# Transposes of the gated residual into the PSUM bank that also accumulates the attention output projection, in an AdaLN, mLSTM and mixture-of-experts kernel

A Trainium2 kernel in raw Bass, reviewed for correctness before it was run.

## The reference

~~~python
import numpy as np
import jax
import jax.numpy as jnp
def _softmax(x, axis=-1):
    return jax.nn.softmax(x, axis=axis)
def _gelu(x):
    return jax.nn.gelu(x, approximate=True)
def _silu(x):
    return jax.nn.silu(x)
def _sigmoid(x):
    return jax.nn.sigmoid(x)
def _layernorm(x, axis=-1, eps=1e-05):
    m = jnp.mean(x, axis=axis, keepdims=True)
    v = jnp.var(x, axis=axis, keepdims=True)
    return (x - m) / jnp.sqrt(v + eps)
def _scatter_add(tgt, idx, src, axis=0):
    return tgt.at[idx].add(src)
def _segment_sum(src, seg, n):
    return jax.ops.segment_sum(src, seg, n)
kernel_name = 'mk_adaln_d1_jaxref_r8_9a4510'
def setup_inputs(seed: int=0):
    np.random.seed(seed)
    _w = jnp.asarray
    def _L0_attn_setup():
        import jax, jax.numpy as jnp
        import numpy as np
        D_MODEL = 128
        D_HEAD = 64
        EPS = 1e-06
        def _forward(x, norm_w, Wq, Wk, Wv, wi_w, wi_b, wf_w, wf_b, Wo, bo, Wout):
            B, T, d_model = x.shape
            d = Wq.shape[0]
            scale = 1.0 / jnp.sqrt(jnp.asarray(d, x.dtype))
            normed = x * jax.lax.rsqrt(jnp.mean(x * x, axis=-1, keepdims=True) + EPS) * norm_w
            q = jnp.einsum('btm,dm->btd', normed, Wq) * scale
            k = jnp.einsum('btm,dm->btd', normed, Wk) * scale
            v = jnp.einsum('btm,dm->btd', normed, Wv)
            zi = jnp.einsum('btm,m->bt', normed, wi_w[0]) + wi_b[0]
            zf = jnp.einsum('btm,m->bt', normed, wf_w[0]) + wf_b[0]
            o = jax.nn.sigmoid(jnp.einsum('btm,dm->btd', normed, Wo) + bo)
            qT = jnp.moveaxis(q, 1, 0)
            kT = jnp.moveaxis(k, 1, 0)
            vT = jnp.moveaxis(v, 1, 0)
            ziT = jnp.moveaxis(zi, 1, 0)
            zfT = jnp.moveaxis(zf, 1, 0)
            oT = jnp.moveaxis(o, 1, 0)
            C0 = jnp.zeros((B, d, d), x.dtype)
            n0 = jnp.zeros((B, d), x.dtype)
            m0 = jnp.full((B,), -jnp.inf, x.dtype)
            def step(carry, inp):
                C, n, m = carry
                q_t, k_t, v_t, zi_t, zf_t, o_t = inp
                m_t = jnp.maximum(zf_t + m, zi_t)
                i_p = jnp.exp(zi_t - m_t)
                f_p = jnp.exp(zf_t + m - m_t)
                C_t = f_p[:, None, None] * C + i_p[:, None, None] * (v_t[:, :, None] * k_t[:, None, :])
                n_t = f_p[:, None] * n + i_p[:, None] * k_t
                Cq = jnp.einsum('bij,bj->bi', C_t, q_t)
                denom = jnp.maximum(jnp.abs(jnp.sum(n_t * q_t, axis=-1, keepdims=True)), 1.0)
                h = o_t * Cq / denom
                return ((C_t, n_t, m_t), h)
            (C_f, n_f, m_f), hT = jax.lax.scan(step, (C0, n0, m0), (qT, kT, vT, ziT, zfT, oT))
            h = jnp.moveaxis(hT, 0, 1)
            out = x + jnp.einsum('btd,md->btm', h, Wout)
            return out
        key = jax.random.key(seed)
        ks = jax.random.split(key, 12)
        s = 0.02
        B, T = (8, 256)
        return {'x': jax.random.normal(ks[0], (B, T, D_MODEL), dtype=jnp.float32), 'norm_w': jnp.ones((D_MODEL,), dtype=jnp.float32), 'Wq': jax.random.normal(ks[1], (D_HEAD, D_MODEL), dtype=jnp.float32) * s, 'Wk': jax.random.normal(ks[2], (D_HEAD, D_MODEL), dtype=jnp.float32) * s, 'Wv': jax.random.normal(ks[3], (D_HEAD, D_MODEL), dtype=jnp.float32) * s, 'wi_w': jax.random.normal(ks[4], (1, D_MODEL), dtype=jnp.float32) * s, 'wi_b': jnp.zeros((1,), dtype=jnp.float32), 'wf_w': jax.random.normal(ks[5], (1, D_MODEL), dtype=jnp.float32) * s, 'wf_b': jnp.zeros((1,), dtype=jnp.float32), 'Wo': jax.random.normal(ks[6], (D_HEAD, D_MODEL), dtype=jnp.float32) * s, 'bo': jnp.zeros((D_HEAD,), dtype=jnp.float32), 'Wout': jax.random.normal(ks[7], (D_MODEL, D_HEAD), dtype=jnp.float32) * s}
    _L0_attn_in = _L0_attn_setup()
    def _L0_ffn_setup():
        import jax, jax.numpy as jnp
        import numpy as np
        HIDDEN = 128
        NUM_EXPERTS = 8
        TOP_K = 2
        B, S = (4, 128)
        key = jax.random.key(seed)
        ks = jax.random.split(key, 8)
        H, E = (HIDDEN, NUM_EXPERTS)
        sc = lambda fan_in: 1.0 / np.sqrt(fan_in)
        x = jax.random.normal(ks[0], (B, S, H), dtype=jnp.float32)
        Wr = jax.random.uniform(ks[1], (H, E), minval=-sc(H), maxval=sc(H), dtype=jnp.float32)
        br = jax.random.uniform(ks[2], (E,), minval=-sc(H), maxval=sc(H), dtype=jnp.float32)
        W1 = jax.random.uniform(ks[3], (E, H, 2 * H), minval=-sc(H), maxval=sc(H), dtype=jnp.float32)
        b1 = jax.random.uniform(ks[4], (E, 2 * H), minval=-sc(H), maxval=sc(H), dtype=jnp.float32)
        W2 = jax.random.uniform(ks[5], (E, 2 * H, H), minval=-sc(2 * H), maxval=sc(2 * H), dtype=jnp.float32)
        b2 = jax.random.uniform(ks[6], (E, H), minval=-sc(2 * H), maxval=sc(2 * H), dtype=jnp.float32)
        return {'x': x, 'Wr': Wr, 'br': br, 'W1': W1, 'b1': b1, 'W2': W2, 'b2': b2}
    _L0_ffn_in = _L0_ffn_setup()
    _L0_c = _w((lambda *s: np.random.randn(*s).astype(np.float32) * 0.05)(8, 128))
    _L0_wmod = _w((lambda *s: np.random.randn(*s).astype(np.float32) * 0.05)(128, 6 * 128) * 128 ** (-0.5))
    _d = {'L0_attn_x': _L0_attn_in['x'], 'L0_attn_norm_w': _L0_attn_in['norm_w'], 'L0_attn_Wq': _L0_attn_in['Wq'], 'L0_attn_Wk': _L0_attn_in['Wk'], 'L0_attn_Wv': _L0_attn_in['Wv'], 'L0_attn_wi_w': _L0_attn_in['wi_w'], 'L0_attn_wi_b': _L0_attn_in['wi_b'], 'L0_attn_wf_w': _L0_attn_in['wf_w'], 'L0_attn_wf_b': _L0_attn_in['wf_b'], 'L0_attn_Wo': _L0_attn_in['Wo'], 'L0_attn_bo': _L0_attn_in['bo'], 'L0_attn_Wout': _L0_attn_in['Wout'], 'L0_ffn_Wr': _L0_ffn_in['Wr'], 'L0_ffn_br': _L0_ffn_in['br'], 'L0_ffn_W1': _L0_ffn_in['W1'], 'L0_ffn_b1': _L0_ffn_in['b1'], 'L0_ffn_W2': _L0_ffn_in['W2'], 'L0_ffn_b2': _L0_ffn_in['b2'], 'L0_c': _L0_c, 'L0_wmod': _L0_wmod}
    _x0 = _d['L0_attn_x']
    _d['L0_attn_x'] = jax.random.normal(jax.random.fold_in(jax.random.key(seed), 1), (8, 512, 128), dtype=_x0.dtype)
    del _x0
    return _d
def reference(L0_attn_x, L0_attn_norm_w, L0_attn_Wq, L0_attn_Wk, L0_attn_Wv, L0_attn_wi_w, L0_attn_wi_b, L0_attn_wf_w, L0_attn_wf_b, L0_attn_Wo, L0_attn_bo, L0_attn_Wout, L0_ffn_Wr, L0_ffn_br, L0_ffn_W1, L0_ffn_b1, L0_ffn_W2, L0_ffn_b2, L0_c, L0_wmod):
    def _L0_attn_ref(x, norm_w, Wq, Wk, Wv, wi_w, wi_b, wf_w, wf_b, Wo, bo, Wout):
        import jax, jax.numpy as jnp
        import numpy as np
        D_MODEL = 128
        D_HEAD = 64
        EPS = 1e-06
        def _forward(x, norm_w, Wq, Wk, Wv, wi_w, wi_b, wf_w, wf_b, Wo, bo, Wout):
            B, T, d_model = x.shape
            d = Wq.shape[0]
            scale = 1.0 / jnp.sqrt(jnp.asarray(d, x.dtype))
            normed = x * jax.lax.rsqrt(jnp.mean(x * x, axis=-1, keepdims=True) + EPS) * norm_w
            q = jnp.einsum('btm,dm->btd', normed, Wq) * scale
            k = jnp.einsum('btm,dm->btd', normed, Wk) * scale
            v = jnp.einsum('btm,dm->btd', normed, Wv)
            zi = jnp.einsum('btm,m->bt', normed, wi_w[0]) + wi_b[0]
            zf = jnp.einsum('btm,m->bt', normed, wf_w[0]) + wf_b[0]
            o = jax.nn.sigmoid(jnp.einsum('btm,dm->btd', normed, Wo) + bo)
            qT = jnp.moveaxis(q, 1, 0)
            kT = jnp.moveaxis(k, 1, 0)
            vT = jnp.moveaxis(v, 1, 0)
            ziT = jnp.moveaxis(zi, 1, 0)
            zfT = jnp.moveaxis(zf, 1, 0)
            oT = jnp.moveaxis(o, 1, 0)
            C0 = jnp.zeros((B, d, d), x.dtype)
            n0 = jnp.zeros((B, d), x.dtype)
            m0 = jnp.full((B,), -jnp.inf, x.dtype)
            def step(carry, inp):
                C, n, m = carry
                q_t, k_t, v_t, zi_t, zf_t, o_t = inp
                m_t = jnp.maximum(zf_t + m, zi_t)
                i_p = jnp.exp(zi_t - m_t)
                f_p = jnp.exp(zf_t + m - m_t)
                C_t = f_p[:, None, None] * C + i_p[:, None, None] * (v_t[:, :, None] * k_t[:, None, :])
                n_t = f_p[:, None] * n + i_p[:, None] * k_t
                Cq = jnp.einsum('bij,bj->bi', C_t, q_t)
                denom = jnp.maximum(jnp.abs(jnp.sum(n_t * q_t, axis=-1, keepdims=True)), 1.0)
                h = o_t * Cq / denom
                return ((C_t, n_t, m_t), h)
            (C_f, n_f, m_f), hT = jax.lax.scan(step, (C0, n0, m0), (qT, kT, vT, ziT, zfT, oT))
            h = jnp.moveaxis(hT, 0, 1)
            out = x + jnp.einsum('btd,md->btm', h, Wout)
            return out
        return _forward(x, norm_w, Wq, Wk, Wv, wi_w, wi_b, wf_w, wf_b, Wo, bo, Wout)
    def _L0_ffn_ref(x, Wr, br, W1, b1, W2, b2):
        import jax, jax.numpy as jnp
        import numpy as np
        HIDDEN = 128
        NUM_EXPERTS = 8
        TOP_K = 2
        B, S = (4, 128)
        B_, S_, H = x.shape
        xf = x.reshape(-1, H)
        logits = xf @ Wr + br
        topk_w, topk_idx = jax.lax.top_k(logits, TOP_K)
        topk_w = jax.nn.softmax(topk_w, axis=-1)
        gate = jnp.sum(jax.nn.one_hot(topk_idx, NUM_EXPERTS, dtype=xf.dtype) * topk_w[..., None], axis=1)
        h = jax.nn.relu(jnp.einsum('th,ehf->etf', xf, W1) + b1[:, None, :])
        y = jnp.einsum('etf,efh->eth', h, W2) + b2[:, None, :]
        out = jnp.einsum('te,eth->th', gate, y)
        return out.reshape(B_, S_, H)
    x = L0_attn_x
    mod = (_silu(L0_c) @ L0_wmod).reshape(L0_c.shape[0], 6, 1, -1)
    sa, ca, ga, sb, cb, gb = (mod[:, 0], mod[:, 1], mod[:, 2], mod[:, 3], mod[:, 4], mod[:, 5])
    ga = (2 * (ga >= 0) - 1) * jnp.maximum(jnp.abs(ga), 0.25)
    gb = (2 * (gb >= 0) - 1) * jnp.maximum(jnp.abs(gb), 0.25)
    h = _layernorm(x, axis=-1) * (1 + ca) + sa
    x = x + ga * _L0_attn_ref(h, L0_attn_norm_w, L0_attn_Wq, L0_attn_Wk, L0_attn_Wv, L0_attn_wi_w, L0_attn_wi_b, L0_attn_wf_w, L0_attn_wf_b, L0_attn_Wo, L0_attn_bo, L0_attn_Wout)
    h = _layernorm(x, axis=-1) * (1 + cb) + sb
    x = x + gb * _L0_ffn_ref(h, L0_ffn_Wr, L0_ffn_br, L0_ffn_W1, L0_ffn_b1, L0_ffn_W2, L0_ffn_b2)
    return x
_drawn_inputs = setup_inputs
def setup_inputs(seed=0):
    import zlib
    import numpy as np
    out = dict(_drawn_inputs(seed))
    spreads = {'L0_attn_norm_w': (1.0, 0.6), 'L0_attn_bo': (0.0, 0.8)}
    factors = {'L0_attn_Wq': 8.0,
     'L0_attn_Wk': 8.0,
     'L0_attn_Wv': 8.0,
     'L0_attn_wi_w': 8.0,
     'L0_attn_wf_w': 8.0,
     'L0_attn_Wo': 8.0,
     'L0_attn_Wout': 8.0,
     'L0_ffn_br': 5.638,
     'L0_ffn_b1': 8.0,
     'L0_ffn_b2': 8.0}
    for name, (base, spread) in spreads.items():
        noise = np.random.default_rng([zlib.crc32(name.encode()), seed]).standard_normal(out[name].shape)
        drawn = base * np.exp(spread * noise) if base else spread * noise
        out[name] = jnp.asarray(drawn.astype(out[name].dtype))
    for name, factor in factors.items():
        out[name] = (out[name] * factor).astype(out[name].dtype)
    return out
~~~

## The kernel before

This version gave wrong values:

~~~text
output 0 (8, 512, 128): relative error 2.024e-01 (under 2e-2 is asked for); farthest at (7, 263, 23): 4.1102294921875 for 2.9116249084472656
~~~

Parts that the change does not touch are left out, as marked.

~~~python
import concourse.bass as bass
from concourse import mybir
from contextlib import ExitStack
def adaln_mlstm_moe_kernel(
    nc: bass.Bass,
    x_in: bass.AP,
    norm_w: bass.AP,
    Wq: bass.AP,
    Wk: bass.AP,
    Wv: bass.AP,
    wi_w: bass.AP,
    wi_b: bass.AP,
    wf_w: bass.AP,
    wf_b: bass.AP,
    Wo: bass.AP,
    bo: bass.AP,
    Wout: bass.AP,
    Wr: bass.AP,
    br: bass.AP,
    W1: bass.AP,
    b1: bass.AP,
    W2: bass.AP,
# ... lines 23 to 26 left out
):
# ... lines 28 to 30 left out
    ALU = mybir.AluOpType
    ACT = mybir.ActivationFunctionType
    P = 128
    B, T, D = x_in.shape
    DH = Wq.shape[0]
    E = Wr.shape[1]
    FF = W1.shape[2]
    NT = T // P
    NU = FF // P
    N = E * NU
    LAG = 3
    NMOD = wmod.shape[1] // D
    LN_EPS, RMS_EPS = 1e-5, 1e-6
    SCALE = float(DH) ** -0.5
    FAR = 1e30
    NZ = DH + 2
    NVO = NZ + DH
    NS = DH + 1
    LO = 32
    GK = LO + E
    R_C, R_B1, R_WI, R_WF, R_NORM, R_END = 0, B, B + E * NU, B + E * NU + 1, B + E * NU + 2, B + E * NU + 3
    WIDTH = [T - P * j for j in range(NT)]
    START = [sum(WIDTH[:j]) for j in range(NT)]
    NW = sum(WIDTH)
    CONSTS = 8 + E
    POOL_STEPS = (1, 8, 9, 10, 11, 12, 13, 14, 15)
    ctx = ExitStack()
    with ctx:
        def sb(name, shape, dt=fp32):
            return ctx.enter_context(nc.sbuf_tensor(name, shape, dt))
        def sem(name):
            return ctx.enter_context(nc.semaphore(name))
        ident = sb("ident", [P, P])
        ones = sb("ones", [P, P])
        tri = sb("tri", [P, P])
# ... lines 66 to 109 left out
        hT = sb("hT", [D, T])
        h_ga = sb("h_ga", [D, T])
        sq = sb("sq", [D, T])
        ms_eps = sb("ms_eps", [P, NT])
# ... lines 114 to 150 left out
        bank = [ctx.enter_context(nc.psum_tensor(f"bank{k}", [P, 512], fp32)) for k in range(8)]
        up_bank, gate_bank, y_bank = bank[0:2], bank[2:4], bank[4]
        bA, bB, bC = bank[5], bank[6], bank[7]
        s_small = sem("s_small")
        s_wqko = sem("s_wqko")
# ... lines 156 to 272 left out
        def last_turns(body):
            body(B - 3, True, True, False, lambda n: True)
            body(B - 2, True, False, False, lambda n: True)
            body(B - 1, False, False, False, lambda n: n < N)
        @block.sync
        def _(sp):
# ... lines 279 to 305 left out
        def _(pool):
            g = nc.gpsimd
            pool.dma_start(vo_raw[0:DH, :], Wv).then_inc(s_wvo, 16)
            pool.dma_start(vo_raw[DH:2 * DH, :], Wo).then_inc(s_wvo, 16)
            g.memset(ident[:, :], 0.0).then_inc(s_pool, 1)
            g.memset(tri[:, :], 1.0).then_inc(s_pool, 1)
            g.memset(far[:, :], 0.0).then_inc(s_pool, 1)
            g.memset(minus_half[:, :], -0.5).then_inc(s_const, 1)
            g.memset(qz[0:DH, :].bitcast(fp32), 0.0).then_inc(s_const, 1)
            pool.wait_ge(s_pool, 3)
            g.affine_select(out=ident[:, :], in_=ident[:, :], compare_op=ALU.not_equal, fill=1.0, base=0,
                            pattern=[[-1, P]], channel_multiplier=1).then_inc(s_const, 1)
            g.memset(ones[:, :], 1.0).then_inc(s_const, 1)
# ... lines 319 to 326 left out
            pool.wait_ge(s_const, CONSTS)
            def norm(k, b, first=False):
                wait_apart(pool, s_mv[k], b + 1)
                g.tensor_scalar(var_eps[k][:, :], mv[k][:, :, 1], LN_EPS, None, ALU.add).then_inc(s_ve[k], 1)
# ... lines 331 to 363 left out
            g.affine_select(out=sel, in_=sel, compare_op=ALU.not_equal, fill=1.0, base=-LO,
                            pattern=[[-1, E], [0, P]], channel_multiplier=1).then_inc(s_sel0, 1)
            body(-2, False, True, True, lambda n: False)
            g.memset(gateT[:, :].bitcast(fp32), 0.0).then_inc(s_sel, 1)
            pool.wait_ge(s_whi, 1)
# ... lines 369 to 376 left out
        def _(act):
# ... lines 378 to 386 left out
            def weights(p, j):
# ... lines 388 to 391 left out
                last.then_inc(s_E, 1)
            def body(b, end, start, ahead, live, weights_hi=False):
                m1, m2 = b + 1, b + 2
                for t in range(LAG, N + LAG):
# ... lines 396 to 400 left out
                    if t == 10 and end:
                        a.activation(row(h2_hi, m1), bC[:, :], ACT.Identity, bias=mods[:, 3, bass.ds(m1, 1)],
                                     scale=mods[:, 4, bass.ds(m1, 1)]).then_inc(s_h2hi, 1)
                    if t == N - 1 and end:
# ... lines 405 to 429 left out
                    if t == 8 and start:
                        a.activation(h_ga[:, :], hT[:, :], ACT.Copy, scale=mods[:, 2, bass.ds(m2, 1)]).then_inc(s_hga, 1)
                    if t == 9 and end:
                        act.wait_ge(s_x2T, m1 + 1)
                        a.activation(h2T[:, :], bC[:, :], ACT.Identity, bias=mods[:, 3, bass.ds(m1, 1)],
                                     scale=mods[:, 4, bass.ds(m1, 1)]).then_inc(s_h2, 1)
                    if t == 10 and start:
# ... lines 437 to 447 left out
                if live(N - 1):
                    act.wait_ge(s_dn, b * N + N)
                    a.activation(y_sb[:, :], y_bank[:, :], ACT.Copy, scale=mods[:, 5, bass.ds(b, 1)]).then_inc(s_ysb, 1)
            body(-2, False, True, True, lambda n: False, weights_hi=True)
            body(-1, True, True, True, lambda n: n >= N)
            with act.Fori(0, B - 3) as b:
# ... lines 454 to 456 left out
        def _(dve):
# ... lines 458 to 500 left out
            def row_diag():
                dve.wait_ge(s_dve0, 3)
                v.tensor_tensor(diag_ga[:, :, :], ident[:, :].unsqueeze(1).to_broadcast([P, B, D]),
                                bcast(mods[:, 2, :], D), ALU.mult).then_inc(s_diag, 1)
            def row_weights():
# ... lines 506 to 511 left out
            def b2_parts():
                dve.wait_ge(s_sel0, 3)
                v.tensor_copy(sel_r[:, :, :], sel).then_inc(s_sel, 1)
                v.memset(b2_hi[:, :].bitcast(fp32), 0.0)
                v.memset(b2_lo[:, :].bitcast(fp32), 0.0).then_inc(s_b2z, 1)
                dve.wait_ge(s_b2z, 1)
                dve.wait_ge(s_b2, 32)
                v.tensor_copy(b2_hi[0:E, :], b2_raw[0:E, :])
                v.tensor_copy(b2_hi[LO:LO + E, :], b2_raw[LO:LO + E, :]).then_inc(s_b2h, 1)
                dve.wait_ge(s_b2h, 1)
                v.tensor_tensor(b2_lo[0:E, :], b2_raw[0:E, :], b2_hi[0:E, :].bitcast(fp32), ALU.subtract).then_inc(s_b2l, 1)
            def scores_times_weights(m, j):
                src = (bC[:, 0:T], bA[:, 0:WIDTH[1]], bC[:, 0:WIDTH[2]], bA[:, WIDTH[1]:T])[j]
                dve.wait_ge(s_E, m * NT + (1, 2, 4, 3)[j])
                dve.wait_ge(s_S, m * NT + (1, 3, 4, 3)[j])
                w = ew[:, START[j]:START[j] + WIDTH[j]]
                v.tensor_tensor(w, w, src, ALU.mult).then_inc(s_P, 1)
            def body(b, end, start, ahead, live, first=False):
                m1, m2 = b + 1, b + 2
                def middle(t):
                    if end:
                        if t == 3:
                            dve.wait_ge(s_den, m1 * 2 + 2)
                            v.reciprocal(rden[:, :], den[:, :]).then_inc(s_rd, 1)
                        if t == 6:
                            wait_apart(dve, s_x1, m1 + 1)
                            norm_stats(1, m1)
                        if t == 11:
                            dve.wait_ge(s_lgp, m1 + 1)
                            v.tensor_tensor(lg[:, :, :], bC[:, 0:NT * E].rearrange("p (j e) -> p j e", j=NT),
                                            br_bc[:, :].unsqueeze(1).to_broadcast([P, NT, E]), ALU.add).then_inc(s_lg, 1)
                        if t == 12:
                            dve.wait_ge(s_mx, m1 + 1)
                            v.tensor_tensor(top_d[:, :], mx[:, :, 1], mx[:, :, 0], ALU.subtract).then_inc(s_td, 1)
                            for j in range(NT):
                                last = v.max_index(ix[:, j, :], mx[:, j, :], lg[:, j, :])
                            last.then_inc(s_ix, 1)
                        if t == 13:
                            dve.wait_ge(s_te, m1 + 1)
                            v.tensor_scalar(top_s[:, :], top_e2[:, :], 1.0, None, ALU.add).then_inc(s_ts, 1)
                            dve.wait_ge(s_ix, m1 + 1)
                            v.tensor_tensor(gate_a[:, :, :], iota_b, ix[:, :, 0:1].to_broadcast([P, NT, E]), ALU.is_equal)
                            v.tensor_tensor(gate_b[:, :, :], iota_b, ix[:, :, 1:2].to_broadcast([P, NT, E]), ALU.is_equal)
                    if start:
                        if t == 7:
                            dve.wait_ge(s_qkT, m2 + 1)
                            v.tensor_tensor(kk[0:DH, :], bB[DH:2 * DH, :], kk[DH:2 * DH, :].bitcast(fp32), ALU.subtract)
                            v.tensor_tensor(qq[DH:2 * DH, :], bB[0:DH, :], qq[0:DH, :].bitcast(fp32), ALU.subtract).then_inc(s_kqlo, 1)
                        if t == 8:
                            v.tensor_copy(qz[DH:2 * DH, :], qq[0:DH, :]).then_inc(s_qz, 1)
                        if t == 9:
                            dve.wait_ge(s_rms, m2 + 1)
                            v.tensor_tensor(rms2[:, :], rms[:, :], rms[:, :], ALU.mult).then_inc(s_rms2, 1)
                            v.reciprocal(rms_inv[:, :], rms[:, :])
                            v.tensor_copy(vs[:, :, DH], rms[:, :])
                    if ahead and t == 4:
                        norm_stats(0, b + 3)
                def after(t):
                    if end:
                        if t == 3:
                            dve.wait_ge(s_rd, m1 + 1)
                            v.tensor_tensor(hh[:, :, :], uh[:, :, :], bcast(rden[:, :], DH), ALU.mult).then_inc(s_hh, 1)
                        if t == 5:
                            dve.wait_ge(s_x1p, m1 + 1)
                            v.tensor_tensor(row(x_all, m1), row(x_all, m1), bC[:, :], ALU.add).then_inc(s_x1, 1)
                        if t == 6:
                            norm_aggr(1, m1)
                        if t == 11:
                            wait_apart(dve, s_lg, m1 + 1)
                            for j in range(NT):
                                last = v.max(mx[:, j, :], lg[:, j, :])
                            last.then_inc(s_mx, 1)
                        if t == 13:
                            dve.wait_ge(s_ts, m1 + 1)
                            v.reciprocal(top_g[:, 0, :], top_s[:, :]).then_inc(s_g1, 1)
                    if end and t == 13:
                        dve.wait_ge(s_g1, m1 + 1)
                        v.tensor_tensor(top_g[:, 1, :], top_g[:, 0, :], top_e2[:, :], ALU.mult).then_inc(s_g2, 1)
                        v.tensor_tensor(gate_a[:, :, :], gate_a[:, :, :], bcast(top_g[:, 0, :], E), ALU.mult)
                        dve.wait_ge(s_g2, m1 + 1)
                        v.tensor_tensor(gate_b[:, :, :], gate_b[:, :, :], bcast(top_g[:, 1, :], E), ALU.mult).then_inc(s_gab2, 1)
                        dve.wait_ge(s_gab2, m1 + 1)
                        v.tensor_tensor(gates[:, :, :], gate_a[:, :, :], gate_b[:, :, :], ALU.add).then_inc(s_gates, 1)
                    if start:
                        if t == 7:
                            dve.wait_ge(s_ms, m2 + 1)
                            v.tensor_scalar(ms_eps[:, :], bA[:, 0:NT], RMS_EPS, None, ALU.add).then_inc(s_mse, 1)
                        if t == 9:
                            dve.wait_ge(s_vz, m2 + 1)
                            for j in range(NT):
                                last = v.scalar_tensor_tensor(zo[:, j, :], vzo(j, NZ, NVO), rms[:, j:j + 1],
                                                              bo_bc[:, :], ALU.mult, ALU.add)
                            last.then_inc(s_zo, 1)
                            dve.wait_ge(s_vz, m2 + 1)
                            for j in range(NT):
                                last = v.scalar_tensor_tensor(zg[:, j, :], vzo(j, DH, NZ), rms[:, j:j + 1],
                                                              zb_bc[:, :], ALU.mult, ALU.add)
                            last.then_inc(s_z, 1)
                            wait_apart(dve, s_z, m2 + 1)
                            v.tensor_tensor_scan(zp[:, :], ones[:, 0:NT - 1], zg[:, 0:NT - 1, 1], 0.0, ALU.mult, ALU.add).then_inc(s_zp, 1)
                            dve.wait_ge(s_rms2, m2 + 1)
                            for h in range(2):
                                last = v.tensor_tensor(vs[:, 2 * h:2 * h + 2, 0:DH], vz[h][:, :, 0:DH],
                                                       bcast(rms2[:, 2 * h:2 * h + 2], DH), ALU.mult)
                            last.then_inc(s_v, 1)
                        if t == 11:
                            dve.wait_ge(s_F, m2 + 1)
                            v.tensor_tensor(a_col[:, :], zg[:, :, 0], bA[:, F0:F0 + NT], ALU.subtract).then_inc(s_a, 1)
                        if t == 12:
                            dve.wait_ge(s_aT, m2 + 1)
                            v.tensor_tensor_scan(m_row[0:1, :], bA[0:1, :], neg_row[0:1, :], -3e38, ALU.max, ALU.max).then_inc(s_M, 1)
                        if t == 13:
                            dve.wait_ge(s_Mb, m2 + 1)
                            v.tensor_tensor(mb[:, :, :], bB[:, :].rearrange("p (j t) -> p j t", j=NT),
                                            far[:, :].unsqueeze(1).to_broadcast([P, NT, P]), ALU.add).then_inc(s_mask, 1)
                        if t in (14, 15):
                            scores_times_weights(m2, t - 14)
                        if t == 16:
                            scores_times_weights(m2, 3)
                            scores_times_weights(m2, 2)
                    if ahead and t == 4:
                        if first:
                            dve.wait_ge(s_xn[0], 1)
                        norm_aggr(0, b + 3)
                for t in range(LAG, N + LAG):
                    if live(t):
                        n, k = t % N, t % 4
                        dve.wait_ge(s_gb, b * E + (t // NU + 1))
                        dve.wait_ge(s_hid, b * N + (t + 1))
                        v.tensor_tensor(hg[k][:, :], hid[k][:, :], gate_bank[n // NU % 2][:, :], ALU.mult).then_inc(s_hg, 1)
                    if t == N - 1 and end:
                        dve.wait_ge(s_ghi, m1 + 1)
                        v.tensor_tensor(row(gateT, m1)[LO:LO + E, :], gate_bank[0][0:E, :],
                                        row(gateT, m1)[0:E, :].bitcast(fp32), ALU.subtract).then_inc(s_glo, 1)
                    middle(t)
                    if live(t - 1) and (t - 1) % N not in POOL_STEPS:
                        k = (t - 1) % 4
                        dve.wait_ge(s_hghi, b * N + t)
                        v.tensor_tensor(hg_lo[k][:, :], hg[k][:, :], hg_hi[k][:, :].bitcast(fp32), ALU.subtract).then_inc(s_lo_dve, 1)
                    after(t)
                    if first and t == 6:
                        row_diag()
                    if first and t == 17:
                        row_weights()
                    if first and t == 10:
                        b2_parts()
                if start:
                    dve.wait_ge(s_pv, m2 + 1)
                    v.tensor_tensor(den[:, :], pv[:, :, DH], rms_inv[:, :], ALU.max).then_inc(s_den, 1)
                    dve.wait_ge(s_th, m2 + 1)
                    v.scalar_tensor_tensor(uh[:, :, :], th[:, :, :], 1.0, pv[:, :, 0:DH], ALU.add, ALU.mult)
                    dve.wait_ge(s_den, m2 * 2 + 1)
                    v.scalar_tensor_tensor(den[:, :], pv[:, :, DH], -1.0, den[:, :], ALU.mult, ALU.max).then_inc(s_den, 1)
                if live(N - 1):
                    dve.wait_ge(s_yT, b + 1)
                    v.tensor_tensor(row(x_all, b), row(x_all, b), bC[:, :], ALU.add).then_inc(s_o, 1)
            F0 = 8
            pv = bA[:, 0:NT * NS].rearrange("p (j n) -> p j n", j=NT)
            vz = [k[:, 0:2 * NVO].rearrange("p (j n) -> p j n", j=2) for k in (bA, bB)]
            iota_b = iota_e[:, :].unsqueeze(1).to_broadcast([P, NT, E])
            dve.wait_ge(s_bc, 80)
            dve.wait_ge(s_x_row1, 16)
            body(-2, False, True, True, lambda n: False, first=True)
            dve.wait_ge(s_x_rest, 16)
            body(-1, True, True, True, lambda n: n >= N)
            with dve.Fori(0, B - 3) as b:
                body(b, True, True, True, lambda n: True)
            last_turns(body)
        @block.tensor
        def _(pe):
            t_ = nc.tensor
            pe.wait_ge(s_const, 3)
            pe.wait_ge(s_small, 80)
            t_.transpose(bank[0][:, 0:R_END], small_rows[:, :], ident[0:R_END, 0:R_END]).then_inc(s_colsT, 1)
            pe.wait_ge(s_wqko, 48)
            pe.wait_ge(s_wvo, 32)
            t_.transpose(bank[1][:, 0:2 * DH], qk_raw[:, :], ident[:, :])
            t_.transpose(bank[2][:, 0:2 * DH], vo_raw[:, :], ident[:, :])
            t_.transpose(bank[3][0:DH, 0:D], wout_raw[:, :], ident[:, :]).then_inc(s_wT, 1)
            pe.wait_ge(s_silu, 1)
            pe.wait_ge(s_wmod, 16)
            for m in range(NMOD):
                last = t_.matmul(bank[4][:, m * B:(m + 1) * B], wmod_sb[:, m * D:(m + 1) * D], silu_c[:, :], start=True, stop=True)
            last.then_inc(s_mod, 1)
            pe.wait_ge(s_proj, 1)
            pe.wait_ge(s_const, CONSTS)
            def row_weights(n):
                pe.wait_ge(s_diag, 1)
                t_.matmul(bank[n][:, :], ones[:, :], diag_ga[:, 4 * n:4 * n + 4, :].rearrange("p b d -> p (b d)"),
                          start=True, stop=True).then_inc(s_gab, 1)
            def scores(j, dst):
                t_.matmul(dst, kk[:, j * P:(j + 1) * P], qq[:, j * P:T], start=True, stop=False)
                t_.matmul(dst, kk[:, j * P:(j + 1) * P], qz[:, j * P:T], start=False, stop=True).then_inc(s_S, 1)
            def chain(b, end, start, t):
                m1, m2 = b + 1, b + 2
                if end:
                    if t == 4:
                        pe.wait_ge(s_hga, m1 + 1)
                        pe.wait_ge(s_rd, m1 + 1)
                        for j in range(NT):
                            t_.transpose(bC[:, j * P:(j + 1) * P], h_ga[:, j * P:(j + 1) * P], ident[:, :])
                        wait_apart(pe, s_hh, m1 + 1)
                        for j in range(NT):
                            last = t_.transpose(bB[0:DH, j * P:(j + 1) * P], hh[:, j, :], ident[:, :])
                        last.then_inc(s_hhT, 1)
                    if t == 5:
                        wait_apart(pe, s_hhc, m1 + 1)
                        wg = wout_ga[:, :, :].rearrange("p b d -> p (b d)")[:, bass.ds(m1 * D, D)]
                        for j in range(NT):
                            last = t_.matmul(bC[:, j * P:(j + 1) * P], hhT[:, j * P:(j + 1) * P], wg, start=False, stop=j == NT - 1,
                                             skip_group_check=True)
                        last.then_inc(s_x1p, 1)
                if start:
                    if t == 4:
                        pe.wait_ge(s_xn[0], m2 + 1)
                        if end:
                            pe.wait_ge(s_den, m1 * 2 + 2)
                        for j in range(NT):
                            last = t_.transpose(bA[:, j * P:(j + 1) * P], xn[0][:, j, :], ident[:, :])
                        last.then_inc(s_xT, 1)
                    if t == 6:
                        pe.wait_ge(s_hT, m2 + 1)
                        t_.matmul(bB[:, :], wqk[:, :], hT[:, :], start=True, stop=True).then_inc(s_qk, 1)
                    if t == 7:
                        pe.wait_ge(s_sq, m2 + 1)
                        for j in range(NT):
                            last = t_.matmul(bA[:, j:j + 1], sq[:, j * P:(j + 1) * P], mean_col[:, :], start=True, stop=True)
                        last.then_inc(s_ms, 1)
                if end:
                    if t == 9:
                        pe.wait_ge(s_xn[1], m1 + 1)
                        for j in range(NT):
                            last = t_.transpose(bC[:, j * P:(j + 1) * P], xn[1][:, j, :], ident[:, :])
                        last.then_inc(s_x2T, 1)
                if start:
                    if t == 11:
                        pe.wait_ge(s_v, m2 + 1)
                        pe.wait_ge(s_z, m2 + 1)
                        pe.wait_ge(s_zo, m2 + 1)
                        F = bA[:, F0:F0 + NT]
                        t_.matmul(F, tri[:, :], zg[:, :, 1], start=True, stop=False, skip_group_check=True)
                        pe.wait_ge(s_zp, m2 + 1)
                        t_.matmul(F[:, 1:NT], ones[:, :], zp[:, :], start=False, stop=True, skip_group_check=True).then_inc(s_F, 1)
                    if t == 12:
                        pe.wait_ge(s_a, m2 + 1)
                        for j in range(NT):
                            last = t_.transpose(bA[0:1, j * P:(j + 1) * P], a_col[:, j:j + 1], ident[:, :])
                        last.then_inc(s_aT, 1)
                        if end:
                            pe.wait_ge(s_lg, m1 + 1)
                        pe.wait_ge(s_qz, m2 + 1)
                        scores(0, bC[:, 0:T])
                    if t == 13:
                        pe.wait_ge(s_zo, m2 + 1)
                        pe.wait_ge(s_M, m2 + 1)
                        t_.matmul(bB[:, :], ones[0:1, :], m_row[0:1, :], start=True, stop=True).then_inc(s_Mb, 1)
                    if t == 14:
                        scores(1, bA[:, 0:WIDTH[1]])
                        scores(3, bA[:, WIDTH[1]:T])
                    if t == 16:
                        wait_apart(pe, s_P, m2 * NT + 1)
                        scores(2, bC[:, 0:WIDTH[2]])
                    if t == 18:
                        pe.wait_ge(s_P, m2 * NT + NT)
                        for q in range(NT):
                            for j in range(q + 1):
                                o = START[j] + (q - j) * P
                                last = t_.matmul(bA[:, q * NS:(q + 1) * NS], ew[:, o:o + P], vs[:, j, :], start=j == 0, stop=j == q)
                        last.then_inc(s_pv, 1)
            def keep_busy(n):
                for _ in range(n):
                    t_.matmul(bank[3][:, 0:P], ident[:, :], ones[:, :], start=True, stop=True)
            def body(b, end, start, ahead, live, first=False, opening=False):
                for t in range(LAG, N + LAG):
                    if first or opening and t < N - 1:
                        keep_busy(2)
                    if opening and t == 5:
                        pe.wait_ge(s_wga, 2)
                    if live(t):
                        n = t % N
                        e, u = divmod(n, NU)
                        own = b if t < N else b + 1
                        if opening and t == N:
                            pe.wait_ge(s_wlo, 2)
                            pe.wait_ge(s_h2lo, 1)
                        if t == N and not opening:
                            wait_apart(pe, s_h2lo, own + 1)
                        if not (opening and t < N + 2):
                            pe.wait_ge(s_hid, b * N + (t - 1))
                        w_hi, w_lo = (w[:, e, u * P:(u + 1) * P] for w in (w1_hi, w1_lo))
                        hx, hl, dst = row(h2_hi, own), row(h2_lo, own), up_bank[n % 2][:, :]
                        t_.matmul(dst, w_hi, hx, start=True, stop=False)
                        t_.matmul(dst, w_lo, hx, start=False, stop=False)
                        t_.matmul(dst, w_hi, hl, start=False, stop=True).then_inc(s_up, 1)
                    if t == (N - 2 if opening else N - 1) and end:
                        pe.wait_ge(s_gates, b + 2)
                        if live(N - 1):
                            wait_apart(pe, s_hg, b * N + (N - 2))
                        for k in range(NT):
                            last = t_.transpose(gate_bank[0][0:E, k * P:(k + 1) * P], gates[:, k, :], ident[:, :])
                        last.then_inc(s_gT, 1)
                    if live(t - LAG):
                        n, k = (t - LAG) % N, (t - LAG) % 4
                        e, u = divmod(n, NU)
                        w_hi, w_lo = w2_hi[:, e, u, :], w2_lo[:, e, u, :]
                        pe.wait_ge(s_hghi, b * N + (n + 1))
                        t_.matmul(y_bank[:, :], w_hi, hg_hi[k][:, :], start=n == 0, stop=False)
                        t_.matmul(y_bank[:, :], w_lo, hg_hi[k][:, :], start=False, stop=False)
                        if n == 0:
                            t_.matmul(y_bank[:, :], b2_hi[:, :], row(gateT, b), start=False, stop=False)
                            t_.matmul(y_bank[:, :], b2_lo[:, :], row(gateT, b), start=False, stop=False)
                        if n in POOL_STEPS:
                            pe.wait_ge(s_lo_pool, b * los(N - 1, True) + los(n, True))
                        else:
                            pe.wait_ge(s_lo_dve, b * los(N - 1, False) + los(n, False))
                        t_.matmul(y_bank[:, :], w_hi, hg_lo[k][:, :], start=False, stop=n == N - 1).then_inc(s_dn, 1)
                    if live(t) and t % NU == 0:
                        own, e = (b, t // NU) if t < N else (b + 1, t // NU - E)
                        if t == N:
                            wait_apart(pe, s_glo, own + 1)
                        elif not (opening and t < N + 3):
                            wait_apart(pe, s_hg, b * N + (t - 2))
                        t_.matmul(gate_bank[e % 2][:, :], sel_r[:, e, :], row(gateT, own), start=True, stop=True).then_inc(s_gb, 1)
                    if t == 9 and start:
                        wait_apart(pe, s_kqlo, b + 3)
                        pe.wait_ge(s_mse, b + 3)
                        for j in range(NT):
                            last = t_.matmul(vzo(j, 0, NVO), hT[:, j * P:(j + 1) * P], wvzo[:, :], start=True, stop=True)
                        last.then_inc(s_vz, 1)
                    if t == 11 and end:
                        pe.wait_ge(s_h2hi, b + 2)
                        for j in range(NT):
                            last = t_.matmul(bC[:, j * E:(j + 1) * E], h2T[:, j * P:(j + 1) * P], wr_sb[:, :], start=True, stop=True)
                        last.then_inc(s_lgp, 1)
                    chain(b, end, start, t)
                    if first and t in (8, 10):
                        row_weights((t - 8) // 2)
                if live(N - 1):
                    pe.wait_ge(s_ysb, b + 1)
                    for k in range(NT):
                        last = t_.transpose(bC[:, k * P:(k + 1) * P], y_sb[:, k * P:(k + 1) * P], ident[:, :])
                    last.then_inc(s_yT, 1)
            F0 = 8
            body(-2, False, True, True, lambda n: False, first=True)
            pe.wait_ge(s_bc, 80)
            pe.wait_ge(s_sel, 2)
            pe.wait_ge(s_b2l, 1)
            body(-1, True, True, True, lambda n: n >= N, opening=True)
            with pe.Fori(0, B - 3) as b:
                body(b, True, True, True, lambda n: True)
            last_turns(body)
_INS = ["L0_attn_x", "L0_attn_norm_w", "L0_attn_Wq", "L0_attn_Wk", "L0_attn_Wv", "L0_attn_wi_w", "L0_attn_wi_b",
        "L0_attn_wf_w", "L0_attn_wf_b", "L0_attn_Wo", "L0_attn_bo", "L0_attn_Wout", "L0_ffn_Wr", "L0_ffn_br",
        "L0_ffn_W1", "L0_ffn_b1", "L0_ffn_W2", "L0_ffn_b2", "L0_c", "L0_wmod"]
def kernel(**inputs):
    import numpy as _np
    import concourse.bacc as _bacc
    from concourse import mybir as _mybir
    from concourse.bass_utils import run_bass_kernel_spmd as _run
    nc = _bacc.Bacc("TRN2", target_bir_lowering=False, num_devices=1)
    arrays, args = {}, []
    for name in _INS:
        a = _np.ascontiguousarray(inputs[name])
        arrays[f"in_{name}_dram"] = a
        args.append(nc.dram_tensor(f"in_{name}_dram", a.shape, _mybir.dt.from_np(a.dtype), kind="ExternalInput").ap())
    shape = inputs["L0_attn_x"].shape
    args.append(nc.dram_tensor("out_0_dram", shape, _mybir.dt.float32, kind="ExternalOutput").ap())
    adaln_mlstm_moe_kernel(nc, *args)
    r = _run(nc, [arrays], core_ids=[0])
    return r.results[0]["out_0_dram"]
~~~

## The change

After the mLSTM block, the kernel forms `x + ga*(h + attn)` by collecting both gated terms in PSUM bank `bC` and adding the bank to `x_all` once. The four 128-column blocks of `h_ga` are transposed into `bC` as one accumulation group: only the first block carries the start flag. The output-projection matmuls then add onto all four blocks with `start=False`. The transposes are written as `matmul(..., is_transpose=True)` so that the group flags can be set.

~~~diff
--- before.py
+++ after.py
@@ -708,9 +708,10 @@
                     if t == 4:
                         pe.wait_ge(s_hga, m1 + 1)
                         pe.wait_ge(s_rd, m1 + 1)
                         for j in range(NT):
-                            t_.transpose(bC[:, j * P:(j + 1) * P], h_ga[:, j * P:(j + 1) * P], ident[:, :])
+                            t_.matmul(bC[:, j * P:(j + 1) * P], h_ga[:, j * P:(j + 1) * P], ident[:, :], start=j == 0, stop=False,
+                                      is_transpose=True, skip_group_check=True)
                         wait_apart(pe, s_hh, m1 + 1)
                         for j in range(NT):
                             last = t_.transpose(bB[0:DH, j * P:(j + 1) * P], hh[:, j, :], ident[:, :])
                         last.then_inc(s_hhT, 1)
~~~

## The check

The check is the build for the chip, then a run in the instruction-level simulator with its race detector on. The run must end, and the outputs must be finite and agree with the reference within bounds. The ways it can end:

A. it passes
B. a data race: two accesses to the same memory (SBUF, PSUM or DRAM) that nothing orders, a PSUM bank conflict among them
C. a semaphore race: a wait that different increments can meet, or an increment or clear that is not ordered with a wait and can change what the wait sees
D. deadlock or hang: instructions wait on each other for ever, whether the build finds the cycle, the simulator stops, or the run times out
E. NaN or inf turns up in an output or on the way
F. wrong values: finite, but they differ from the reference by more than the check allows
G. a read of memory that was never written or still holds another tile's data, or an access out of bounds
H. the build refuses the kernel: no space, an operand or instruction that the hardware rules do not allow, or a check of the builder such as low-precision accumulation
I. the chip stops the program with an error

## The review, before the run

**What was wrong before.** `t_.transpose` takes no flags here, so each of the four transposes acted as its own group with start set. By the Trainium skill's PSUM page, a start clears the written bits of the whole 2 KiB bank in the quadrants written, not just its own columns. `bC[:, 0:512]` in fp32 is exactly one bank. After block 3 only columns 384..511 had their bits set. The projection matmuls (`start=False`) then overwrote blocks 0 to 2 and added only in block 3.

**Does the reported error fit that alone?** The modulation is tiny, so |ga| is 0.25, and losing `ga*h` in three blocks of four gives an rms error of 0.25·√0.75 ≈ 0.217. The output rms is about 1.08: 1.06 in variance from x(1±0.25), about 0.11 from attention, little from the experts. The ratio is about 0.20, against the reported 0.2024. Losing all four blocks would give about 0.23. So block 3 most likely did accumulate, which also says that an fp32 transpose sets the bits in the simulator. The worst point, token 263, lies in block 2. Its difference of 1.2 is 0.25 times an h of about 4.8, a plausible extreme. No second fault is needed to explain the number.

**New flags, traced.**
- j=0, `start=True`: clears the bits of all of `bC` over 128 partitions, writes columns 0..127 and sets their bits.
- j=1..3, `start=False`: the bits are clear, so each overwrites its block and sets its bits. Old scores or y data in the bank is not added.
- t == 5: four matmuls with `start=False` find every bit set and add. The last has `stop=True`.
- Between t=4 and t=5 the PE writes `bB`, `bA` and at most banks 1, 3 and 4, never `bC`, so nothing clears these bits.

**Transpose rules.** `h_ga`, `ident` and the banks are fp32. The PSUM page's rule that a transpose never accumulates and always clears covers 1- and 2-byte elements only. With fp32 the flags behave as for a matmul.

**Operands.** Matmul computes `lhsT.T @ rhs`; with `h_ga` block j as lhsT and `ident` as rhs this is the block transposed, [token, D]. The projection writes the same layout (`hhT` block as lhsT, `wg` as rhs). `row(x_all, m1)` is added to it unchanged.

**Ordering on `bC`.** The previous body's last reader is DVE's `x_all` add at the end of the body or, where `live(N - 1)` is false, its `scores_times_weights(m2, 2)` at t=16. PE waits `s_rd >= m1 + 1`, posted by a later DVE instruction. DVE's read at t=5 waits `s_x1p`. The t=9 transposes wait `s_xn[1]`, downstream of that read. The edit changes no wait or increment.

**Reuse of `h_ga`.** ACT writes it at t == 8 for m2 and posts `s_hga`; PE waits `s_hga >= m1 + 1` one body later. The overwrite at t == 8 of that body should follow PE's t == 4 through the `s_xT`/`hT`/`s_qk` chain, since PE completes in order. Some ACT lines are not shown, but that path is unchanged.

**Counts.** The replaced transposes carried no increment; neither do the new matmuls. `s_hhT` still fires once per trip on the later `hh` transposes. Bodies -1 to B-2 have `end` set, giving B trips for m1 = 0..B-1.

**Group checker.** All the `bC` matmuls in this group pass `skip_group_check=True`. Blocks 0 to 2 were already read without a stop of their own in the earlier version, and the `F` group does the same with `F[:, 0]`. Neither stopped the run.

**Uninitialised reads.** Blocks 1 to 3 overwrite where the bit is clear, so stale bytes never enter the sum.

**Least trusted place.** `is_transpose=True` on `matmul` with `start=False, stop=False`. A builder could refuse a transpose that is not a complete group, or the simulator could treat its bits differently from a matmul's. The 3-of-4 arithmetic argues against the latter.

Chances: A 0.85, B 0.02, C 0.01, D 0.01, E 0.01, F 0.05, G 0.01, H 0.04, I 0.00.

Forecast: A

## The result

The version passed the check.

## Why

The change sets the written bits of one PSUM bank, and the two versions differ only there. The earlier one ran and was wrong by 2.024e-01; this one passed. The flags on the `h_ga` transposes therefore decided the result.

**Start flag.** `bC` is `[P, 512]` in fp32, one 2 KiB bank, and the four blocks `bC[:, j * P:(j + 1) * P]` fill it. The Trainium skill's PSUM page says a start clears the bits of the whole bank in the quadrants written. It leaves the data in place. With `start=j == 0` that happens once, before blocks 1 to 3 are written. Each of those finds its bits clear, overwrites and sets them.

**Adding.** At `t == 5` the projection uses `start=False` for every `j`, so it adds wherever bits are set. All four blocks now qualify. Earlier, the likely reading is that each `t_.transpose` acted as a start of its own and only block 3 kept its bits. Losing `ga*h` in three blocks of four predicts about 0.20, and the worst token, 263, lies in block 2. Both fit.

**Between the two steps.** The matmuls and transposes PE issues from the `h_ga` transposes to the projection target `bB`, `bA` or other banks. None writes `bC`, so nothing clears the bits or changes the data.

**Old contents.** Earlier scores, and in live bodies the `y_sb` transposes, leave data and set bits in `bC`. The single start at `j == 0` removes those bits. With `start=False` on all four, a block whose bits were still set would be added to old data: by the same reading, blocks 0 and 1 where `scores(2, bC[:, 0:WIDTH[2]])` wrote the bank last, and block 3 where the `y_sb` transposes did. That is not run.

**Projection flag.** `start=j == 0` on the projection would have cleared the transposes' bits and lost `ga*h` again. That is not run.

**Layout.** The operands keep the order of `t_.transpose(out, in_, identity)`: the `h_ga` block, then `ident`. The result is `[token, D]`, as `hhT` times `wg` gives and as the add into `row(x_all, m1)` needs.

**Ordering.** PE waits on `s_hga` and `s_rd` before the transposes. `s_rd` is posted by a DVE instruction that follows the previous body's last read of `bC`. DVE reads the sum only after `dve.wait_ge(s_x1p, m1 + 1)`. The edit moves no wait and no increment.

**Not settled.** The final relative error is not printed, so the margin is unknown. How `t_.transpose` sets its flags inside is inferred from the wrong value and the repair. The passing run shows that a flagged fp32 transpose was accepted and gave good numbers. It does not show whether the stop flag or `skip_group_check=True` was needed on these instructions.

## On a chip

The PSUM page reports that an fp32 transpose sets its written bits on trn2, and limits the rule that a transpose always clears the bank to 1- and 2-byte elements. It gives no direct measurement of an fp32 transpose without a start in a bank that already holds other blocks, so that step rests on the simulator run. Nothing shown is a run on a chip.

## The review in hindsight

The forecast of A was right. The deciding step was tracing the bits block by block: "j=0, `start=True`: clears the bits of all of `bC` over 128 partitions", then an overwrite that finds the bits clear and sets them in blocks 1 to 3, then an add at `t == 5`. Checking that the old error had the size of three lost blocks made a second fault unlikely.

There is one real flaw. On whether the simulator treats a transpose's bits differently from a matmul's, the review says "The 3-of-4 arithmetic argues against the latter." It does so only in part. The arithmetic suggests that a transpose sets its own block's bits and that a later one clears the earlier ones. A simulator in which every transpose clears the bank whatever its flag would have given the same 0.20 before the change, and would give it again after. What supported the new flags before the run was the PSUM page's limit of the always-clear rule to 1- and 2-byte elements, together with the fp32 operands, which the review also cites. The passing run then settled it for the simulator.

## What to carry to other kernels

When several transposes or matmuls fill column blocks of one PSUM bank and a later matmul is to add onto them, list the start flag of every instruction in that bank. A start clears the bits of the whole bank in its quadrants, so where the adds come only after all the blocks are filled, among the instructions that fill blocks in the same quadrants of that bank only the first may carry it. Compare the measured error with the share of blocks that would be lost: here three of four matched. Check the element size too, since the PSUM page says 1- and 2-byte transposes clear the bank and never accumulate, whatever their flag.
